# A change to a kernel

A Trainium2 kernel in raw Bass. Each change is traced through the code before it is run; then its result is given, and at the end why.

## The inputs

From the reference program:

~~~python
kernel_name = 'mk_lm_tower_d1_tok_ids1024_r4_026ec1'
~~~

The reference program's inputs, by name, type and shape:

~~~text
x: int32 [2, 1024]
L0_tok_domain_map: int32 [50257]
L0_tok_emb_table: float32 [50257, 256]
L0_tok_W_exp: float32 [8, 32, 256]
L0_tok_W_proj: float32 [8, 256, 32]
L0_attn_Wqkv_w: float32 [768, 256]
L0_attn_Wqkv_b: float32 [768]
L0_attn_out_w: float32 [256, 256]
L0_attn_out_b: float32 [256]
L0_attn_W_static: float32 [16, 16, 16]
L0_attn_Lambda_raw: float32 [16, 16, 16]
L0_attn_Gamma: float32 [16, 16, 16]
L0_ffn_weight: float32 [256, 256]
L0_ffn_bias: float32 [256]
~~~

## The kernel

This version passes the check below. Parts that the changes do not touch are left out, as marked.

~~~python
from contextlib import ExitStack
import numpy as np
import concourse.bass as bass
from concourse import mybir
from concourse.alu_op_type import AluOpType as ALU
F32 = mybir.dt.float32
BF16 = mybir.dt.bfloat16
I32 = mybir.dt.int32
ACT = mybir.ActivationFunctionType
AX = mybir.AxisListType
P = 128
BATCH, SEQ, DIM, HEADS, HD = 2, 1024, 256, 16, 16
TOKENS = BATCH * SEQ
NTILE = TOKENS // P
T = 512
TT = T // P
NC = TOKENS // T
KD = DIM // P
HG = HEADS * HD // P
UNITS = HG * HD
NB = 4
NA = HD // NB
PARTS = 3
NDOM, EXP = 8, 32
ROUND = 12582912.0
QMAX, QEPS, LNEPS = 127.0, 1e-8, 1e-5
LAG = 8
LEAD = 4
NVR, NVG, NU, NZ = 2, 4, 4, 8
FRONT, BACK, OWN = 1, -1, 0
PE_PLAN = [(0, OWN, "q", 1), (5, BACK, "attn", 0), (5.5, BACK, "attn", 1), (7, FRONT, "base_t", 0),
# ... lines 32 to 53 stand in the diff
        for tau, kind, name, half in plan:
            c = phase + kind
            if 0 <= c < NC:
                when = tau + phase * UNITS + lead
                at.setdefault(int(when // 1), []).append((when, name, c, half))
    for tau, name, half in setup:
# ... lines 60 to 72 stand in the diff
        hg, m = divmod(n, HD)
        return c, n, hg, m % NA, m // NA
    with ExitStack() as ctx:
        def sb(name, shape, dt=F32):
            return ctx.enter_context(nc.sbuf_tensor(name, shape, dt))
        def ps(name, shape, dt=F32):
            return ctx.enter_context(nc.psum_tensor(name, shape, dt))
        def sem(name):
            return ctx.enter_context(nc.semaphore(name))
        ids_sb = sb("ids_sb", [P, NTILE], I32)
        wexp = sb("wexp", [P, KD, NDOM * EXP])
        wproj = sb("wproj", [P, KD, DIM])
        wq = sb("wq", [P, KD, DIM])
        wk = sb("wk", [P, KD, DIM])
        wv = sb("wv", [P, KD, DIM])
        wo = sb("wo", [P, HG, DIM])
        wf = sb("wf", [P, KD, DIM])
        wf_parts = sb("wf_parts", [P, PARTS, KD, DIM], BF16)
        bq = sb("bq", [P, HG])
        bk = sb("bk", [P, HG])
        bk4 = sb("bk4", [P, HG])
# ... lines 94 to 106 stand in the diff
        rnd = sb("rnd", [P, 1])
        rnd_neg = sb("rnd_neg", [P, 1])
        dom_i = sb("dom_i", [P, NTILE], I32)
        dom_f = sb("dom_f", [P, NTILE])
        tok = sb("tok", [P, NTILE, DIM])
        emb_t = sb("emb_t", [P, KD, T])
        act_t = sb("act_t", [P, KD, T])
        masked = sb("masked", [P, TT, DIM])
        tmp_f = sb("tmp_f", [P, TT, DIM])
        tmp_b = sb("tmp_b", [P, TT, DIM])
# ... lines 117 to 123 stand in the diff
        vg = sb("vg", [P, NVG, T])
        uu = sb("uu", [P, NU, T])
        state = sb("state", [P, UNITS, T])
        zz = sb("zz", [P, NZ, T])
        bn = sb("bn", [P, 2, TT, 6])
        mv = sb("mv", [P, 2, TT, 2])
        ve = sb("ve", [P, 2, TT])
        sd = sb("sd", [P, 2, TT])
        nr = sb("nr", [P, 2, 4, TT])
        rstd = sb("rstd", [P, 2, TT])
        nmr = sb("nmr", [P, 2, TT])
        am = sb("am", [P, TT])
        xs = sb("xs", [P, TT])
        xinv = sb("xinv", [P, TT])
        wam = sb("wam", [P, KD])
        ws = sb("ws", [P, KD])
        winv = sb("winv", [P, KD])
        vr_ps = ps("vr_ps", [P, NVR, T])
        q_ps = ps("q_ps", [P, HG, T])
        y_ps = ps("y_ps", [P, T])
        scr = ps("scr", [P, 2, T])
        r_ps = ps("r_ps", [P, T])
        scr_two = [scr[:, i, :].rearrange("p (b d) -> p b d", b=2) for i in range(2)]
        scr_bf = [scr[:, i, 0:T // 2].bitcast(BF16).rearrange("p (k t) -> p k t", k=KD) for i in range(2)]
        s_ids = sem("s_ids")
        s_w_tok, s_w_tok2, s_w_qkv, s_w_unit, s_w_back = (sem(n) for n in ("s_w_tok", "s_w_tok2", "s_w_qkv", "s_w_unit", "s_w_back"))
        s_base = [sem(f"s_base{c}") for c in range(NC)]
        s_dom = [sem(f"s_dom{c}") for c in range(NC)]
        s_const = sem("s_const")
        s_cast = sem("s_cast")
        s_sig = sem("s_sig")
        s_ret = sem("s_ret")
        s_full = [sem("s_full0"), sem("s_full1")]
        s_free = [sem("s_free0"), sem("s_free1")]
        s_var = [sem("s_var1"), sem("s_var2")]
# ... lines 159 to 169 stand in the diff
        s_stored = sem("s_stored")
        s_vr = sem("s_vr")
        s_vg = sem("s_vg")
        s_u = sem("s_u")
        s_scan = sem("s_scan")
# ... lines 175 to 180 stand in the diff
            bank, before = use[name, c, h]
            eng.wait_ge(s_full[bank], before + 1)
            return bank
        def taken(eng, name, c, h):
            bank, before = use[name, c, h]
            eng.wait_ge(s_free[bank], before + 1)
        block = ctx.enter_context(nc.Block())
        @block.sync
        def _(sp):
            sp.dma_start(ids_sb[:], ids).then_inc(s_ids, 16)
            for dst, src in ((idf, ident), (wexp, w_exp), (domcol, dom_of_col)):
                sp.dma_start(dst[:], src).then_inc(s_w_tok, 16)
            sp.dma_start(wproj[:], w_proj).then_inc(s_w_tok2, 16)
            for dst, src in ((wv, w_v), (bv, b_v), (wk, w_k), (bk, b_k), (wq, w_q), (bq, b_q)):
# ... lines 195 to 211 stand in the diff
                    sp.dma_start(out_v[2 * c + h], tok[:, TT * c + 2 * h:TT * c + 2 * h + 2, :]).then_inc(s_stored, 16)
            move_v(0)
            for c in range(1, NC):
                if c >= 2:
                    store(c - 2)
                move_v(c)
            store(NC - 2)
            store(NC - 1)
            sp.wait_ge(s_stored, 16 * 2 * NC)
        @block.gpsimd
        def _(pool):
            pool.wait_ge(s_ids, 16)
            def gather(c, t):
                ix = bass.IndirectOffsetOnAxis(ap=ids_sb[:, TT * c + t:TT * c + t + 1], axis=0)
                pool.indirect_dma_start(tok[:, TT * c + t, :], None, table, ix).then_inc(s_base[c], 16)
            def domain(c, t):
# ... lines 228 to 241 stand in the diff
                    pool.wait_ge(s_w_back, 80)
# ... lines 243 to 249 stand in the diff
                    if n == 0:
                        taken(pool, "k", c, 0)
                        taken(pool, "k", c, 1)
                    pool.wait_ge(s_vg, slot + 1)
                    if slot >= NU:
                        pool.wait_ge(s_scan, slot - NU + 1)
                    pool.tensor_tensor(uu[:, slot % NU, :], vg[:, slot % NVG, :], kk[:, c % 2, hg, :],
                                       ALU.mult).then_inc(s_u, 1)
                for name, c, h in pool_at.get(slot, []):
                    stage[name](c, h)
        @block.scalar
        def _(act):
            act.wait_ge(s_w_tok, 48)
# ... lines 263 to 269 stand in the diff
            act.activation(bk4[:], bk[:], ACT.Copy, scale=0.25).then_inc(s_cast, 1)
            act.wait_ge(s_cast, 4)
            def evacuate(name, dst, reader):
                def step(c, h):
                    bank = filled(act, name, c, h)
                    if c >= 1 and reader:
                        filled(act, reader[0], c - 1, h if reader[1] is None else reader[1])
# ... lines 277 to 303 stand in the diff
                    act.wait_ge(s_u, UNITS * (c - 1))
                act.activation(kk[:, c % 2, hg, :], scr[:, bank, :], ACT.Identity, bias=bk4[:, hg:hg + 1],
                               scale=HD ** -0.5).then_inc(s_free[bank], 1)
            def y(c, hg):
                act.wait_ge(s_y, (UNITS * c + HD * (hg + 1)) // NA)
                if c >= 1:
                    filled(act, "attn", c - 1, 1)
                act.activation(y_t[:, hg, :], y_ps[:], ACT.Copy).then_inc(s_yt, 1)
            def sqrt(n):
                def step(c, _):
                    act.wait_ge(s_var[n], c + 1)
                    act.activation(sd[:, n, :], ve[:, n, :], ACT.Sqrt).then_inc(s_sqrt[n], 1)
                return step
            def xhat(n, dst):
                def step(c, _):
                    if n == 0 and c >= 1:
                        filled(act, "xhat_t", c - 1, 1)
                    act.wait_ge(s_rstd[n], c + 1)
                    for t in range(TT):
                        last = act.activation(dst[:, t, :], tok[:, TT * c + t, :], ACT.Identity,
                                              bias=nmr[:, n, t:t + 1], scale=rstd[:, n, t:t + 1])
                    last.then_inc(s_xhat[n], 1)
                return step
            def quant(c, _):
                act.wait_ge(s_amax, c + 1)
                for t in range(TT):
                    last = act.activation(tmp_b[:, t, :], tmp_b[:, t, :], ACT.Identity, bias=rnd[:],
                                          scale=xinv[:, t:t + 1])
                last.then_inc(s_cast, 1)
                act.wait_ge(s_cast, 5 + c)
                if c >= 1:
                    filled(act, "xq_t", c - 1, 1)
                act.activation(xq[:], tmp_b[:], ACT.Identity, bias=rnd_neg[:]).then_inc(s_xq, 1)
            def xq_evac(c, h):
                bank = filled(act, "xq_t", c, h)
                if c >= 1:
# ... lines 340 to 345 stand in the diff
                    last = act.activation(wf[:, k_, :], wf[:, k_, :], ACT.Identity, bias=rnd[:],
                                          scale=winv[:, k_:k_ + 1])
                last.then_inc(s_wq, 1)
            def w_hi(*_):
                for k_ in range(KD):
                    bank = filled(act, "w_t", 0, k_)
                    last = act.activation(wf_parts[:, 0, k_, :], scr[:, bank, 0:DIM], ACT.Copy)
                last.then_inc(s_wq, 1)
            def w_mid(*_):
                taken(act, "w_t", 0, 0)
                taken(act, "w_t", 0, 1)
# ... lines 357 to 365 stand in the diff
                    if slot >= NVG:
                        act.wait_ge(s_u, slot - NVG + 1)
                    n = slot % UNITS
                    act.activation(vg[:, slot % NVG, :], vr_ps[:, slot % NVR, :], ACT.Copy,
                                   scale=gam_sb[:, n:n + 1]).then_inc(s_vg, 1)
                for name, c, h in act_at.get(slot, []):
                    stage[name](c, h)
        @block.vector
        def _(dve):
            chain = [0]
            def link(ins):
                chain[0] += 1
# ... lines 378 to 380 left out
            dve.memset(rnd_neg[:], -ROUND).then_inc(s_const, 1)
            dve.wait_ge(s_sig, 1)
            dve.tensor_scalar(r_ps[:, 0:UNITS], lam_sb[:], -1.0, 1.0, ALU.mult, ALU.add).then_inc(s_ret, 1)
            def mask(c, h):
                if h == 0:
                    dve.wait_ge(s_dom[c], 16 * TT)
                    link(dve.tensor_copy(dom_f[:, TT * c:TT * c + TT], dom_i[:, TT * c:TT * c + TT]))
                bank = filled(dve, "expand", c, h)
                if c >= 1:
                    filled(dve, "masked_t", c - 1, h)
                for i in range(2):
                    t = 2 * h + i
# ... lines 393 to 403 stand in the diff
                    if h == 0:
                        return
                    link(last)
                    for t in range(TT):
                        last = dve.bn_aggr(mv[:, n, t, :], bn[:, n, t, :])
                    link(last)
                    dve.tensor_scalar(ve[:, n, :], mv[:, n, :, 1], LNEPS, None, ALU.add).then_inc(s_var[n], 1)
                return step
            def rsqrt(n):
                def step(c, _):
                    dve.wait_ge(s_sqrt[n], c + 1)
                    r0, sq, vs, fix = (nr[:, n, i, :] for i in range(4))
                    link(dve.reciprocal(r0, sd[:, n, :]))
                    link(dve.tensor_tensor(sq, r0, r0, ALU.mult))
                    link(dve.tensor_tensor(vs, sq, ve[:, n, :], ALU.mult))
                    link(dve.tensor_scalar(fix, vs, -0.5, 1.5, ALU.mult, ALU.add))
                    link(dve.tensor_tensor(rstd[:, n, :], r0, fix, ALU.mult))
                    dve.scalar_tensor_tensor(nmr[:, n, :], mv[:, n, :, 0], -1.0, rstd[:, n, :], ALU.mult,
                                             ALU.mult).then_inc(s_rstd[n], 1)
                return step
            def amax(c, _):
                dve.wait_ge(s_xhat[1], c + 1)
                link(dve.tensor_reduce(am[:], tmp_b[:], AX.X, ALU.max, apply_absolute_value=True))
                link(dve.tensor_scalar(xs[:], am[:], QEPS, 1.0 / QMAX, ALU.max, ALU.mult))
                dve.reciprocal(xinv[:], xs[:]).then_inc(s_amax, 1)
            def finish(c, h):
                bank = filled(dve, "ffn", c, h)
                if h == 0:
                    dve.wait_ge(s_h2b, c + 1)
                for i in range(2):
                    t = 2 * h + i
# ... lines 435 to 440 stand in the diff
                link(dve.tensor_scalar(ws[:], wam[:], QEPS, 1.0 / QMAX, ALU.max, ALU.mult))
                dve.reciprocal(winv[:], ws[:]).then_inc(s_wq, 1)
            def w_deq(*_):
                dve.wait_ge(s_wq, 2)
                for k_ in range(KD):
                    last = dve.tensor_scalar(wf[:, k_, :], wf[:, k_, :], -ROUND, ws[:, k_:k_ + 1], ALU.add, ALU.mult)
                last.then_inc(s_wq, 1)
            def w_res(*_):
                dve.wait_ge(s_wq, 4)
                for k_ in range(KD):
                    bank = filled(dve, "w_t", 0, k_)
                    dve.tensor_tensor(wf[:, k_, :], scr[:, bank, 0:DIM], wf_parts[:, 0, k_, :], ALU.subtract)\
                       .then_inc(s_free[bank], 1)
            def w_lo(*_):
                dve.wait_ge(s_wq, 5)
                dve.tensor_tensor(wf_parts[:, 2], wf[:], wf_parts[:, 1], ALU.subtract).then_inc(s_wq, 1)
            def scan(g):
                c, n, hg, a, b = unit(g)
                dve.wait_ge(s_u, g + 1)
                start = 0.0 if c % (SEQ // T) == 0 else state[:, n, T - 1:T]
                dve.tensor_tensor_scan(state[:, n, :], r_ps[:, n:n + 1].to_broadcast([P, T]), uu[:, g % NU, :],
                                       start, ALU.mult, ALU.add).then_inc(s_scan, 1)
            def product(g):
# ... lines 464 to 476 stand in the diff
                if 0 <= slot < NC * UNITS:
# ... lines 478 to 485 stand in the diff
        def _(pe):
            def scratch(name, c, h):
                bank, before = use[name, c, h]
                if before:
                    pe.wait_ge(s_free[bank], before)
                return bank
            def transposes(name, src, wait, ident_, view):
                def step(c, h):
                    bank = scratch(name, c, h)
                    wait(c, h)
                    for i in range(2):
                        for k_ in range(KD):
                            last = pe.transpose(view[bank][:, k_, P * i:P * i + P],
                                                src(c, 2 * h + i)[:, P * k_:P * k_ + P], ident_[:])
                    last.then_inc(s_full[bank], 1)
                return step
            def token_major(name, weight):
                def step(c, h):
                    bank = scratch(name, c, h)
                    if (name, c, h) == ("corr", 0, 0):
                        pe.wait_ge(s_cast, 3)
                    for i in range(2):
# ... lines 508 to 514 stand in the diff
                def step(c, hg):
                    bank = scratch(name, c, hg)
                    if c == 0:
                        pe.wait_ge(s_w_qkv, 96)
                    for k_ in range(KD):
                        last = pe.matmul(scr[:, bank, :], weight[:, k_, P * hg:P * hg + P], act_t[:, k_, :],
# ... lines 521 to 536 stand in the diff
                bank = scratch("ffn", c, h)
                if c == 0:
                    pe.wait_ge(s_wq, 6)
                taken(pe, "xq_t", c, h)
                for i in range(2):
                    t = 2 * h + i
                    for n in range(PARTS * KD):
                        p, k_ = n // KD, n % KD
                        last = pe.matmul(scr_two[bank][:, i, :], xq_t[:, k_, P * t:P * t + P], wf_parts[:, p, k_, :],
                                         start=(n == 0), stop=(n == PARTS * KD - 1))
                last.then_inc(s_full[bank], 1)
            def w_t(_, k_):
                bank = scratch("w_t", 0, k_)
                pe.wait_ge(s_wq, 3)
                for o in range(KD):
                    last = pe.transpose(scr[:, bank, P * o:P * o + P], wf[:, o, P * k_:P * k_ + P], idf[:])
                last.then_inc(s_full[bank], 1)
            stage = {"base_t": transposes("base_t", lambda c, t: tok[:, TT * c + t, :],
                                          lambda c, h: pe.wait_ge(s_base[c], 16 * TT), idf, scr_two),
                     "expand": token_major("expand", wexp),
                     "masked_t": transposes("masked_t", lambda c, t: masked[:, t, :],
                                            lambda c, h: taken(pe, "expand", c, h), idf, scr_two),
# ... lines 559 to 565 stand in the diff
            operand = {"expand": "base_t", "corr": "masked_t", "v": "xhat_t", "k": "xhat_t", "q": "xhat_t"}
# ... lines 567 to 573 stand in the diff
                  .then_inc(s_vr, 1)
            def collect(g):
# ... lines 576 to 585 stand in the diff
                if slot == 0:
                    pe.wait_ge(s_cast, 4)
                if 0 <= slot < NC * UNITS:
                    spread(slot)
                g = slot - LAG - NA + 1
                if g >= 0 and g % NA == 0 and g < NC * UNITS:
                    collect(g)
                for name, c, h in pe_at.get(slot, []):
                    if name in ("v", "k", "q"):
                        taken(pe, operand[name], c, 0)
                        taken(pe, operand[name], c, 1)
                    elif name in operand:
                        taken(pe, operand[name], c, h)
                    stage[name](c, h)
def kernel(**inputs):
    import concourse.bacc as _bacc
    from concourse.bass_utils import run_bass_kernel_spmd as _run
    def halves(m):
        return m.reshape(KD, P, -1).transpose(1, 0, 2)
    g = {k: np.asarray(v) for k, v in inputs.items()}
    rows = np.arange(DIM).reshape(HG, P // HD, NA, NB).transpose(0, 2, 1, 3).reshape(-1)
    w_qkv, b_qkv = g["L0_attn_Wqkv_w"], g["L0_attn_Wqkv_b"]
    def per_unit(m):
        m = m.reshape(HG, P // HD, NA, NB, HD).transpose(1, 4, 0, 3, 2)
        return m.reshape(P, UNITS)
    h8 = np.arange(P) // HD
    sel_v = np.zeros((PARTS, P // HD, NB, NB, P), np.float32)
    sel_y = np.zeros((P, NB, P // HD, NB), np.float32)
    for b in range(NB):
# ... lines 615 to 622 stand in the diff
        "table": g["L0_tok_emb_table"],
        "w_exp": halves(g["L0_tok_W_exp"].reshape(NDOM * EXP, DIM).T),
        "w_proj": halves(g["L0_tok_W_proj"].transpose(0, 2, 1).reshape(NDOM * EXP, DIM)),
        "w_q": halves(w_qkv[:DIM].T),
        "w_k": halves(w_qkv[DIM:2 * DIM].T),
        "w_v": halves(w_qkv[2 * DIM:][rows].T),
        "b_q": b_qkv[:DIM].reshape(HG, P).T,
        "b_k": b_qkv[DIM:2 * DIM].reshape(HG, P).T,
# ... lines 631 to 644 stand in the diff
    nc = _bacc.Bacc("TRN2", target_bir_lowering=False, num_devices=1)
    args = {}
    for name, a in arrays.items():
        arrays[name] = a = np.ascontiguousarray(a)
        args[name] = nc.dram_tensor(f"in_{name}", a.shape, mybir.dt.from_np(a.dtype), kind="ExternalInput").ap()
    out = nc.dram_tensor("out_h", (BATCH, SEQ, DIM), F32, kind="ExternalOutput").ap()
    tower_kernel(nc, out=out, **args)
    r = _run(nc, [{f"in_{name}": a for name, a in arrays.items()}], core_ids=[0])
    return r.results[0]["out_h"]
~~~

## The check

Each version is built for the chip and then run in the instruction-level simulator with its race detector on. The run must end, and the outputs must be finite and agree with the reference within bounds. A version can fail by a data race, a semaphore race, a deadlock, NaN or inf, wrong values, a read of memory that it has not written, or a refusal by the build. The simulator fills memory that was never written with NaN and refuses most reads of bytes that still belong to an earlier tile.

## Change 1, to the kernel above

~~~diff
--- before.py
+++ after.py
@@ -32,22 +32,22 @@
            (7.5, FRONT, "base_t", 1), (8.5, FRONT, "expand", 0), (9.2, FRONT, "expand", 1), (10, BACK, "xq_t", 0),
            (10.5, BACK, "xq_t", 1), (12, BACK, "ffn", 0), (12.5, BACK, "ffn", 1), (13, FRONT, "masked_t", 0),
            (13.5, FRONT, "masked_t", 1), (14.5, FRONT, "corr", 0), (15.2, FRONT, "corr", 1), (18, FRONT, "xhat_t", 0),
-           (18.5, FRONT, "xhat_t", 1), (19.5, FRONT, "v", 0), (20.5, FRONT, "v", 1), (21.5, FRONT, "k", 0),
-           (22.5, FRONT, "k", 1), (23.5, FRONT, "q", 0)]
-ACT_PLAN = [(1, OWN, "q", 1), (4, BACK, "y", 1), (6.4, BACK, "sqrt2", 0), (7.3, BACK, "xhat2", 0),
+           (18.5, FRONT, "xhat_t", 1), (19.5, FRONT, "v", 0), (20.1, FRONT, "v", 1), (21, FRONT, "v_less", 0), (21.2, FRONT, "v_less", 1), (22, FRONT, "v_less2", 0),
+           (22.2, FRONT, "v_less2", 1), (22.5, FRONT, "k", 0), (23.5, FRONT, "k", 1), (24.5, FRONT, "q", 0)]
+ACT_PLAN = [(1, OWN, "q", 1), (4, BACK, "y", 1), (5.5, BACK, "attn", 0), (6, BACK, "attn", 1), (6.4, BACK, "sqrt2", 0), (7.3, BACK, "xhat2", 0),
             (7.5, FRONT, "base_t", 0), (8, FRONT, "base_t", 1), (9, BACK, "quant", 0), (10.5, BACK, "xq_t", 0),
             (11, BACK, "xq_t", 1), (13.8, FRONT, "masked_t", 0), (14.2, FRONT, "masked_t", 1),
-            (16.4, FRONT, "sqrt1", 0), (17.3, FRONT, "xhat", 0), (18.5, FRONT, "xhat_t", 0),
-            (19, FRONT, "xhat_t", 1), (20, OWN, "y", 0), (20.4, FRONT, "v", 0), (21, FRONT, "v", 1),
-            (21.5, FRONT, "v_hi", 0), (22.2, FRONT, "k", 0), (23.4, FRONT, "k", 1), (23.6, FRONT, "v_mid", 0),
-            (24.5, FRONT, "q", 0)]
-DVE_PLAN = [(6, BACK, "attn", 0), (6.3, BACK, "attn", 1), (7, BACK, "rstd2", 0), (8, BACK, "amax", 0),
+            (15, FRONT, "corr", 0), (15.6, FRONT, "corr", 1), (16.4, FRONT, "sqrt1", 0), (17.3, FRONT, "xhat", 0), (18.5, FRONT, "xhat_t", 0),
+            (19, FRONT, "xhat_t", 1), (20, OWN, "y", 0), (20.4, FRONT, "v_hi", 0), (21, FRONT, "v_hi", 1),
+            (21.5, FRONT, "v_mid", 0), (22, FRONT, "v_mid", 1), (22.5, FRONT, "v_lo", 0), (23, FRONT, "v_lo", 1), (23.2, FRONT, "k", 0), (24.4, FRONT, "k", 1),
+            (25.5, FRONT, "q", 0)]
+DVE_PLAN = [(6, BACK, "stat2", 0), (6.3, BACK, "stat2", 1), (7, BACK, "rstd2", 0), (8, BACK, "amax", 0),
             (9.3, FRONT, "mask", 0), (9.8, FRONT, "mask", 1), (13, BACK, "out", 0), (13.4, BACK, "out", 1),
-            (15.2, FRONT, "corr", 0), (16, FRONT, "corr", 1), (17, FRONT, "rstd1", 0)]
-POOL_PLAN = [(-30, FRONT, "gather", 0), (-29, FRONT, "gather", 1), (-28, FRONT, "gather", 2), (-27, FRONT, "gather", 3), (-25, FRONT, "domain", 0), (-24, FRONT, "domain", 1), (-23, FRONT, "domain", 2), (-22, FRONT, "domain", 3), (9, BACK, "bias", 0), (22, FRONT, "v_res", 0), (24, FRONT, "v_lo", 0)]
+            (15.2, FRONT, "stat1", 0), (16, FRONT, "stat1", 1), (17, FRONT, "rstd1", 0)]
+POOL_PLAN = [(-30, FRONT, "gather", 0), (-29, FRONT, "gather", 1), (-28, FRONT, "gather", 2), (-27, FRONT, "gather", 3), (-25, FRONT, "domain", 0), (-24, FRONT, "domain", 1), (-23, FRONT, "domain", 2), (-22, FRONT, "domain", 3), (9, BACK, "bias", 0)]
 PE_SETUP = [(5, "w_t", 0), (5.5, "w_t", 1)]
-ACT_SETUP = [(4, "w_round", 0), (6, "w_hi", 0), (9, "w_mid", 0)]
-DVE_SETUP = [(3, "w_amax", 0), (5, "w_deq", 0), (7, "w_res", 0), (10, "w_lo", 0)]
+ACT_SETUP = [(10, "bo_hi", 0), (12, "bo_mid", 0), (14, "bo_lo", 0), (4, "w_round", 0), (6, "w_hi", 0), (9, "w_mid", 0)]
+DVE_SETUP = [(11, "bo_less", 0), (13, "bo_less2", 0), (3, "w_amax", 0), (5, "w_deq", 0), (7, "w_res", 0), (10, "w_lo", 0)]
 def calendar(plan, setup, lead):
     at = {}
     for phase in range(-1, NC + 1):
@@ -60,13 +60,13 @@
         at.setdefault(int(tau + lead), []).append((tau + lead, name, 0, half))
     return {slot: [entry[1:] for entry in sorted(todo)] for slot, todo in at.items()}
 def tower_kernel(nc, ids, domain_map, table, w_exp, w_proj, w_q, w_k, w_v, b_q, b_k, b_v, w_o, b_o,
-                 static, lam, gam, w_f, b_f, dom_of_col, ident, first_row, sel_v, sel_y, out):
+                 static, lam, gam, w_f, b_f, dom_of_col, ident, first_rows, sel_v, sel_y, out):
     pe_at = calendar(PE_PLAN, PE_SETUP, LEAD)
     act_at = calendar(ACT_PLAN, ACT_SETUP, LEAD)
     dve_at = calendar(DVE_PLAN, DVE_SETUP, 0)
     pool_at = calendar(POOL_PLAN, [], 0)
     SLOTS = range(-3 * UNITS, (NC + 1) * UNITS)
-    uses = [key for slot in SLOTS for key in pe_at.get(slot, [])]
+    uses = [key for slot in SLOTS for key in pe_at.get(slot, []) if not key[0].startswith("v_less")]
     use = {key: (n % 2, n // 2) for n, key in enumerate(uses)}
     def unit(g):
         c, n = divmod(g, UNITS)
@@ -94,13 +94,17 @@
         bv = sb("bv", [P, HG])
         bo = sb("bo", [P, DIM])
         bf = sb("bf", [P, DIM])
-        wst = sb("wst", [P, UNITS])
+        wst = sb("wst", [P, HG, P])
         lam_sb = sb("lam_sb", [P, UNITS])
         gam_sb = sb("gam_sb", [P, UNITS])
         domcol = sb("domcol", [P, NDOM * EXP])
         idf = sb("idf", [P, P])
         idb = sb("idb", [P, P], BF16)
-        row0 = sb("row0", [P, P])
+        rows32 = sb("rows32", [PARTS * 32, P])
+        rows = sb("rows", [PARTS * 32, P], BF16)
+        bo_part = sb("bo_part", [P, PARTS - 1, DIM], BF16)
+        bo_rows = sb("bo_rows", [PARTS * 32, DIM], BF16)
+        neg_idb = sb("neg_idb", [P, P], BF16)
         selv32 = sb("selv32", [PARTS * 32, NB, P])
         selv = sb("selv", [PARTS * 32, NB, P], BF16)
         sely = sb("sely", [P, NB, 32])
@@ -117,7 +121,7 @@
         xq = sb("xq", [P, TT, DIM], BF16)
         xq_t = sb("xq_t", [P, KD, T], BF16)
         kk = sb("kk", [P, 2, HG, T])
-        vv = sb("vv", [P, HG, T])
+        q_sb = sb("q_sb", [P, HG, T])
         v_part = [sb(f"v_part{p}", [P, HG, T], BF16) for p in range(PARTS)]
         v_rows = sb("v_rows", [PARTS * 32, 2, HG, NA, T], BF16)
         y_t = sb("y_t", [P, HG, T])
@@ -159,11 +163,9 @@
         s_sqrt = [sem("s_sqrt1"), sem("s_sqrt2")]
         s_rstd = [sem("s_rstd1"), sem("s_rstd2")]
         s_xhat = [sem("s_xhat1"), sem("s_xhat2")]
-        s_vhi = sem("s_vhi")
-        s_vres = sem("s_vres")
-        s_vmid = sem("s_vmid")
-        s_vlo = sem("s_vlo")
-        s_vrows = sem("s_vrows")
+        s_vleft = [sem("s_vleft0"), sem("s_vleft1")]
+        s_vpart = [sem("s_vhi"), sem("s_vmid")]
+        s_vrows = [sem(f"s_vrows{p}") for p in range(PARTS)]
         s_amax = sem("s_amax")
         s_xq = sem("s_xq")
         s_h2b = sem("s_h2b")
@@ -175,6 +177,7 @@
         s_z = sem("s_z")
         s_y = sem("s_y")
         s_yt = sem("s_yt")
+        s_bo = sem("s_bo")
         s_wq = sem("s_wq")
         s_dve = sem("s_dve")
         def filled(eng, name, c, h):
@@ -195,17 +198,21 @@
                 sp.dma_start(dst[:], src).then_inc(s_w_qkv, 16)
             for dst, src in ((lam_sb, lam), (gam_sb, gam), (wst, static), (selv32, sel_v), (sely, sel_y)):
                 sp.dma_start(dst[:], src).then_inc(s_w_unit, 16)
-            for dst, src in ((wf, w_f), (wo, w_o), (bo, b_o), (row0, first_row), (bf, b_f)):
+            for dst, src in ((wf, w_f), (wo, w_o), (bo, b_o), (rows32, first_rows), (bf, b_f)):
                 sp.dma_start(dst[:], src).then_inc(s_w_back, 16)
             out_v = out.rearrange("b (c t p) d -> (b c) p t d", c=2 * SEQ // T, p=P)
             def move_v(c):
                 if c >= 2:
                     sp.wait_ge(s_vr, UNITS * (c - 1))
-                for p, ready in enumerate((s_vhi, s_vmid, s_vlo)):
-                    sp.wait_ge(ready, c + 1)
+                for p in range(PARTS):
+                    if p < PARTS - 1:
+                        sp.wait_ge(s_vpart[p], HG * (c + 1))
+                    else:
+                        taken(sp, "v", c, 0)
+                        taken(sp, "v", c, 1)
                     for a in range(NA):
                         sp.dma_start(v_rows[32 * p:32 * p + 32, c % 2, :, a, :],
-                                     v_part[p][32 * a:32 * a + 32, :, :]).then_inc(s_vrows, 16)
+                                     v_part[p][32 * a:32 * a + 32, :, :]).then_inc(s_vrows[p], 16)
             def store(c):
                 for h in range(2):
                     taken(sp, "ffn", c, h)
@@ -228,14 +235,6 @@
                 ix = bass.IndirectOffsetOnAxis(ap=ids_sb[:, TT * c + t:TT * c + t + 1], axis=0)
                 pool.indirect_dma_start(dom_i[:, TT * c + t:TT * c + t + 1], None, domain_map, ix)\
                     .then_inc(s_dom[c], 16)
-            def v_res(c, _):
-                pool.wait_ge(s_vhi, c + 1)
-                pool.tensor_tensor(vv[:], vv[:], v_part[0][:], ALU.subtract).then_inc(s_vres, 1)
-            def v_lo(c, _):
-                pool.wait_ge(s_vmid, c + 1)
-                if c >= 1:
-                    pool.wait_ge(s_vrows, 16 * PARTS * NA * c)
-                pool.tensor_tensor(v_part[2][:], vv[:], v_part[1][:], ALU.subtract).then_inc(s_vlo, 1)
             def bias(c, _):
                 pool.wait_ge(s_xhat[1], c + 1)
                 if c == 0:
@@ -243,7 +242,7 @@
                 h = tok[:, TT * c:TT * c + TT, :]
                 pool.tensor_tensor(h, h, bf[:].rearrange("p (o d) -> p o d", o=1).to_broadcast([P, TT, DIM]),
                                    ALU.add).then_inc(s_h2b, 1)
-            stage = {"gather": gather, "domain": domain, "v_res": v_res, "v_lo": v_lo, "bias": bias}
+            stage = {"gather": gather, "domain": domain, "bias": bias}
             for slot in SLOTS:
                 if 0 <= slot < NC * UNITS:
                     c, n, hg, a, b = unit(slot)
@@ -263,7 +262,8 @@
             act.activation(idb[:], idf[:], ACT.Copy).then_inc(s_cast, 1)
             act.wait_ge(s_w_unit, 80)
             act.activation(lam_sb[:], lam_sb[:], ACT.Sigmoid).then_inc(s_sig, 1)
-            act.activation(selv[:], selv32[:], ACT.Copy).then_inc(s_cast, 1)
+            act.activation(selv[:], selv32[:], ACT.Copy)
+            act.activation(neg_idb[:], idf[:], ACT.Copy, scale=-1.0).then_inc(s_cast, 1)
             act.wait_ge(s_w_tok2, 16)
             act.activation(wproj[:], wproj[:], ACT.Copy, scale=0.1).then_inc(s_cast, 1)
             act.wait_ge(s_w_qkv, 96)
@@ -277,27 +277,29 @@
                     act.activation(dst[:, :, T // 2 * h:T // 2 * (h + 1)], scr_two[bank], ACT.Copy)\
                        .then_inc(s_free[bank], 1)
                 return step
+            def residual(name):
+                def step(c, h):
+                    bank = filled(act, name, c, h)
+                    act.activation(tok[:, TT * c + 2 * h:TT * c + 2 * h + 2, :], scr_two[bank], ACT.Copy)\
+                       .then_inc(s_free[bank], 1)
+                return step
             def q(c, hg):
                 bank = filled(act, "q", c, hg)
                 if c >= 1:
-                    act.wait_ge(s_z, UNITS * (c - 1) + HD * (hg + 1))
+                    act.wait_ge(s_y, (UNITS * (c - 1) + HD * (hg + 1)) // NA)
+                act.activation(q_sb[:, hg, :], scr[:, bank, :], ACT.Identity, bias=bq[:, hg:hg + 1])
                 act.activation(q_ps[:, hg, :], scr[:, bank, :], ACT.Identity, bias=bq[:, hg:hg + 1])\
                    .then_inc(s_free[bank], 1)
-            def v(c, hg):
-                bank = filled(act, "v", c, hg)
-                if c >= 1 and hg == 0:
-                    act.wait_ge(s_vlo, c)
-                act.activation(vv[:, hg, :], scr[:, bank, :], ACT.Identity, bias=bv[:, hg:hg + 1])\
-                   .then_inc(s_free[bank], 1)
-            def v_hi(c, _):
-                taken(act, "v", c, 0)
-                taken(act, "v", c, 1)
-                if c >= 1:
-                    act.wait_ge(s_vrows, 16 * PARTS * NA * c)
-                act.activation(v_part[0][:], vv[:], ACT.Copy).then_inc(s_vhi, 1)
-            def v_mid(c, _):
-                act.wait_ge(s_vres, c + 1)
-                act.activation(v_part[1][:], vv[:], ACT.Copy).then_inc(s_vmid, 1)
+            def v_part_of(p):
+                def step(c, hg):
+                    bank = filled(act, "v", c, hg)
+                    if p:
+                        act.wait_ge(s_vleft[p - 1], HG * c + hg + 1)
+                    if c >= 1 and hg == 0:
+                        act.wait_ge(s_vrows[p], 16 * NA * c)
+                    act.activation(v_part[p][:, hg, :], scr[:, bank, :], ACT.Identity, bias=bv[:, hg:hg + 1])\
+                       .then_inc(s_free[bank] if p == PARTS - 1 else s_vpart[p], 1)
+                return step
             def k(c, hg):
                 bank = filled(act, "k", c, hg)
                 if c >= 2:
@@ -340,6 +342,18 @@
                     filled(act, "ffn", c - 1, h)
                 act.activation(xq_t[:, :, T // 2 * h:T // 2 * (h + 1)], scr_bf[bank], ACT.Copy)\
                    .then_inc(s_free[bank], 1)
+            def bo_hi(*_):
+                act.wait_ge(s_w_back, 80)
+                act.activation(rows[:], rows32[:], ACT.Copy)
+                act.activation(bo_part[:, 0, :], bo[:], ACT.Copy).then_inc(s_bo, 1)
+            def bo_mid(*_):
+                act.wait_ge(s_bo, 2)
+                act.activation(bo_rows[0:32, :], bo_part[0:32, 0, :], ACT.Copy)
+                act.activation(bo_rows[32:64, :], bo[32:64, :], ACT.Copy)
+                act.activation(bo_part[:, 1, :], bo[:], ACT.Copy).then_inc(s_bo, 1)
+            def bo_lo(*_):
+                act.wait_ge(s_bo, 4)
+                act.activation(bo_rows[64:96, :], bo[64:96, :], ACT.Copy).then_inc(s_bo, 1)
             def w_round(*_):
                 act.wait_ge(s_wq, 1)
                 for k_ in range(KD):
@@ -357,9 +371,10 @@
                 act.activation(wf_parts[:, 1], wf[:], ACT.Copy).then_inc(s_wq, 1)
             stage = {"base_t": evacuate("base_t", emb_t, ("corr", None)), "masked_t": evacuate("masked_t", emb_t, None),
                      "xhat_t": evacuate("xhat_t", act_t, ("q", 1)),
-                     "q": q, "v": v, "v_hi": v_hi, "v_mid": v_mid, "k": k, "y": y, "sqrt1": sqrt(0),
+                     "corr": residual("corr"), "attn": residual("attn"),
+                     "q": q, "v_hi": v_part_of(0), "v_mid": v_part_of(1), "v_lo": v_part_of(2), "k": k, "y": y, "sqrt1": sqrt(0),
                      "sqrt2": sqrt(1), "xhat": xhat(0, tmp_f), "xhat2": xhat(1, tmp_b), "quant": quant,
-                     "xq_t": xq_evac, "w_round": w_round, "w_hi": w_hi, "w_mid": w_mid}
+                     "xq_t": xq_evac, "w_round": w_round, "bo_hi": bo_hi, "bo_mid": bo_mid, "bo_lo": bo_lo, "w_hi": w_hi, "w_mid": w_mid}
             for slot in SLOTS:
                 if 0 <= slot < NC * UNITS:
                     act.wait_ge(s_vr, slot + 1)
@@ -393,11 +408,8 @@
                     last = dve.scalar_tensor_tensor(masked[:, t, :], domcol[:], dom_f[:, TT * c + t:TT * c + t + 1],
                                                     scr_two[bank][:, i, :], ALU.is_equal, ALU.mult)
                 last.then_inc(s_free[bank], 1)
-            def residual(n, name):
+            def stats(n, name):
                 def step(c, h):
-                    bank = filled(dve, name, c, h)
-                    x = tok[:, TT * c + 2 * h:TT * c + 2 * h + 2, :]
-                    dve.tensor_tensor(x, x, scr_two[bank], ALU.add).then_inc(s_free[bank], 1)
                     taken(dve, name, c, h)
                     for t in (2 * h, 2 * h + 1):
                         last = dve.bn_stats(bn[:, n, t, :], tok[:, TT * c + t, :])
@@ -435,6 +447,12 @@
                     x = tok[:, TT * c + t, :]
                     last = dve.scalar_tensor_tensor(x, scr_two[bank][:, i, :], xs[:, t:t + 1], x, ALU.mult, ALU.add)
                 last.then_inc(s_free[bank], 1)
+            def bo_less(*_):
+                dve.wait_ge(s_bo, 1)
+                dve.tensor_tensor(bo[:], bo[:], bo_part[:, 0, :], ALU.subtract).then_inc(s_bo, 1)
+            def bo_less2(*_):
+                dve.wait_ge(s_bo, 3)
+                dve.tensor_tensor(bo[:], bo[:], bo_part[:, 1, :], ALU.subtract).then_inc(s_bo, 1)
             def w_amax(*_):
                 dve.wait_ge(s_w_back, 80)
                 link(dve.tensor_reduce(wam[:], wf[:], AX.X, ALU.max, apply_absolute_value=True))
@@ -464,13 +482,13 @@
                 c, n, hg, a, b = unit(g)
                 if n % HD == 0:
                     taken(dve, "q", c, hg)
-                dve.wait_ge(s_scan, g + 1)
+                dve.wait_ge(s_scan, g + 2)
                 if g >= NZ:
-                    dve.wait_ge(s_y, (g - NZ) // NA + 1)
-                dve.scalar_tensor_tensor(zz[:, g % NZ, :], state[:, n, :], wst[:, n:n + 1], q_ps[:, hg, :], ALU.add,
-                                         ALU.mult).then_inc(s_z, 1)
-            stage = {"mask": mask, "corr": residual(0, "corr"), "rstd1": rsqrt(0), "attn": residual(1, "attn"),
-                     "rstd2": rsqrt(1), "amax": amax, "out": finish, "w_amax": w_amax, "w_deq": w_deq,
+                    dve.wait_ge(s_y, (g + 1 - NZ) // NA + 1)
+                q = q_ps[:, hg, :].rearrange("p (o t) -> p o t", o=1).to_broadcast([P, 2, T])
+                dve.tensor_tensor(zz[:, g % NZ:g % NZ + 2, :], state[:, n:n + 2, :], q, ALU.mult).then_inc(s_z, 1)
+            stage = {"mask": mask, "stat1": stats(0, "corr"), "rstd1": rsqrt(0), "stat2": stats(1, "attn"),
+                     "rstd2": rsqrt(1), "amax": amax, "out": finish, "w_amax": w_amax, "bo_less": bo_less, "bo_less2": bo_less2, "w_deq": w_deq,
                      "w_res": w_res, "w_lo": w_lo}
             dve.wait_ge(s_w_tok, 48)
             for slot in SLOTS:
@@ -478,8 +496,8 @@
                     if slot == 0:
                         dve.wait_ge(s_ret, 1)
                     scan(slot)
-                if 0 < slot <= NC * UNITS:
-                    product(slot - 1)
+                if 2 < slot <= NC * UNITS + 1 and slot % 2:
+                    product(slot - 3)
                 for name, c, h in dve_at.get(slot, []):
                     stage[name](c, h)
         @block.tensor
@@ -508,7 +526,9 @@
                         t = 2 * h + i
                         for k_ in range(KD):
                             last = pe.matmul(scr_two[bank][:, i, :], emb_t[:, k_, P * t:P * t + P], weight[:, k_, :],
-                                             start=(k_ == 0), stop=(k_ == KD - 1))
+                                             start=(k_ == 0), stop=(k_ == KD - 1 and name == "expand"))
+                        if name == "corr":
+                            last = pe.matmul(scr_two[bank][:, i, :], idf[:], tok[:, TT * c + t, :], start=False, stop=True)
                     last.then_inc(s_full[bank], 1)
                 return step
             def channel_major(name, weight):
@@ -521,16 +541,34 @@
                                          start=(k_ == 0), stop=(k_ == KD - 1))
                     last.then_inc(s_full[bank], 1)
                 return step
+            def v(c, hg):
+                bank = scratch("v", c, hg)
+                if c == 0:
+                    pe.wait_ge(s_w_qkv, 96)
+                for k_ in range(KD):
+                    last = pe.matmul(scr[:, bank, :], wv[:, k_, P * hg:P * hg + P], act_t[:, k_, :],
+                                     start=(k_ == 0), stop=(k_ == KD - 1))
+                last.then_inc(s_full[bank], 1)
+            def v_less(p):
+                def step(c, hg):
+                    bank, _ = use["v", c, hg]
+                    pe.wait_ge(s_vpart[p], HG * c + hg + 1)
+                    pe.matmul(scr[:, bank, :], neg_idb[:], v_part[p][:, hg, :], start=False, stop=True,
+                              skip_group_check=True).then_inc(s_vleft[p], 1)
+                return step
             def attn(c, h):
                 bank = scratch("attn", c, h)
                 pe.wait_ge(s_yt, HG * (c + 1))
                 if c == 0:
                     pe.wait_ge(s_w_back, 80)
+                    pe.wait_ge(s_bo, 5)
                 for i in range(2):
                     t = 2 * h + i
-                    pe.matmul(scr_two[bank][:, i, :], row0[:], bo[:], start=True, stop=False)
+                    x = scr_two[bank][:, i, :]
+                    pe.matmul(x, rows[:], bo_rows[:], start=True, stop=False)
+                    pe.matmul(x, idf[:], tok[:, TT * c + t, :], start=False, stop=False)
                     for hg in range(HG):
-                        last = pe.matmul(scr_two[bank][:, i, :], y_t[:, hg, P * t:P * t + P], wo[:, hg, :],
+                        last = pe.matmul(x, y_t[:, hg, P * t:P * t + P], wo[:, hg, :],
                                          start=False, stop=(hg == HG - 1))
                 last.then_inc(s_full[bank], 1)
             def ffn(c, h):
@@ -559,7 +597,7 @@
                      "corr": token_major("corr", wproj),
                      "xhat_t": transposes("xhat_t", lambda c, t: tmp_f[:, t, :],
                                           lambda c, h: pe.wait_ge(s_xhat[0], c + 1), idf, scr_two),
-                     "v": channel_major("v", wv), "k": channel_major("k", wk), "q": channel_major("q", wq),
+                     "v": v, "v_less": v_less(0), "v_less2": v_less(1), "k": channel_major("k", wk), "q": channel_major("q", wq),
                      "xq_t": transposes("xq_t", lambda c, t: xq[:, t, :], lambda c, h: pe.wait_ge(s_xq, c + 1),
                                         idb, scr_bf),
                      "attn": attn, "ffn": ffn, "w_t": w_t}
@@ -567,7 +605,8 @@
             def spread(g):
                 c, n, hg, a, b = unit(g)
                 if n == 0:
-                    pe.wait_ge(s_vrows, 16 * PARTS * NA * (c + 1))
+                    for p in range(PARTS):
+                        pe.wait_ge(s_vrows[p], 16 * NA * (c + 1))
                 if g >= NVR:
                     pe.wait_ge(s_vg, g - NVR + 1)
                 pe.matmul(vr_ps[:, g % NVR, :], selv[:, b, :], v_rows[:, c % 2, hg, a, :], start=True, stop=True)\
@@ -576,10 +615,13 @@
                 c, n, hg, a, b = unit(g)
                 if n % HD == 0 and g > 0:
                     pe.wait_ge(s_yt, g // HD)
-                pe.wait_ge(s_z, g + NA)
+                if b == 0:
+                    taken(pe, "q", c, hg)
+                    pe.matmul(y_ps[:], wst[:, hg, :], q_sb[:, hg, :], start=True, stop=True)
+                pe.wait_ge(s_z, (g + NA) // 2)
                 for a in range(NA):
                     last = pe.matmul(y_ps[32 * a:32 * a + 32, :], sely[:, b, :], zz[:, (g + a) % NZ, :],
-                                     start=(b == 0), stop=(b == NB - 1))
+                                     start=False, stop=True, skip_group_check=True)
                 last.then_inc(s_y, 1)
             pe.wait_ge(s_w_tok, 48)
             for slot in SLOTS:
@@ -615,8 +657,13 @@
         for h in range(P // HD):
             sel_v[:, h, b, b, h8 == h] = 1.0
             sel_y[h8 == h, b, h, b] = 1.0
-    first_row = np.zeros((P, P), np.float32)
-    first_row[0] = 1.0
+    first_rows = np.zeros((PARTS * 32, P), np.float32)
+    first_rows[::32] = 1.0
+    static = np.zeros((P // HD, HD, HG, NA, P // HD, NB), np.float32)
+    w = g["L0_attn_W_static"].reshape(HG, P // HD, NA, NB, HD)
+    for h in range(P // HD):
+        static[h, :, :, :, h, :] = w[:, h].transpose(3, 0, 1, 2)
+    static = static.reshape(P, HG, P)
     arrays = {
         "ids": g["x"].reshape(NTILE, P).T,
         "domain_map": g["L0_tok_domain_map"].reshape(-1, 1),
@@ -631,14 +678,14 @@
         "b_v": b_qkv[2 * DIM:][rows].reshape(HG, P).T,
         "w_o": halves(g["L0_attn_out_w"].T[rows]),
         "b_o": np.broadcast_to(g["L0_attn_out_b"], (P, DIM)),
-        "static": per_unit(g["L0_attn_W_static"]),
+        "static": static,
         "lam": per_unit(g["L0_attn_Lambda_raw"]),
         "gam": per_unit(g["L0_attn_Gamma"]),
         "w_f": halves(g["L0_ffn_weight"]),
         "b_f": np.broadcast_to(g["L0_ffn_bias"], (P, DIM)),
         "dom_of_col": np.broadcast_to(np.arange(NDOM * EXP, dtype=np.float32) // EXP, (P, NDOM * EXP)),
         "ident": np.eye(P, dtype=np.float32),
-        "first_row": first_row,
+        "first_rows": first_rows,
         "sel_v": sel_v.reshape(PARTS * 32, NB, P),
         "sel_y": sel_y.reshape(P, NB, 32),
     }
~~~

### Trace

1. Hunks in diff order.
 - Plans: PE gains `v_less`, `v_less2`. ACT takes `attn` and `corr` evacuation and `v_hi/v_mid/v_lo` per half. DVE gets `stat1/stat2` and `bo_less*`. POOL loses `v_res`, `v_lo`.
 - `uses` skips `v_less*`, so those own no scratch use.
 - Buffers: `wst` [P,HG,P]; `rows32`, `rows`, `bo_part`, `bo_rows`, `neg_idb` added; `row0` gone; `q_sb` replaces `vv`.
 - Semaphores: `s_vleft`, `s_vpart`, per-part `s_vrows`, `s_bo`.
 - SP `move_v` waits per part; Pool stages are removed.
 - ACT: `neg_idb`, `residual`, `q` written twice, `v_part_of`, `bo_*`.
 - DVE: `stats`, `bo_less*`, paired `product`, issued at slot g+3.
 - PE: identity adds in `corr` and `attn`, `v`, `v_less`, per-part waits, static matmul in `collect`.
 - Host: `first_rows`, new `static`.

2. Space. All `sb` lines are printed. Seven weights of 2048 B plus `wf_parts` 3072 make 17408. `tok` 16384; `emb_t`, `act_t`, `masked`, `tmp_f`, `tmp_b` 20480; `xq`, `xq_t` 4096; `kk` 8192; `q_sb` 4096; `v_part` 6144; `v_rows` 16384; `y_t` 4096; `vg`, `uu` 16384; `state` 65536; `zz` 16384: running total 195584. Selectors 2048+1024+512 give 199168. `domcol`, `bo`, `bf`, `wst` 4096, `idf` 512, `idb` and `neg_idb` 512, rows 768, `bo_part` and `bo_rows` 1536, `lam`/`gam` 256: 206848. The small arrays are under 1 KiB, about 207.8 thousand bytes. The Trainium skill's SBUF page gives about 208 KiB (212992) usable. It fits. PSUM stays 2+2+1+2+1 = 8 banks.

3. V split. `v(c,0)` on PE is at 23.5, `v(c,1)` at 24.1, `v_less` at 25 and 25.2, `v_less2` at 26 and 26.2, `k` at 26.5 and 27.5. ACT has `v_hi` 24.4, 25; `v_mid` 25.5, 26; `v_lo` 26.5, 27. Could PE write a bank that ACT still reads? `v_less` waits `s_vpart[p]` >= 2c+hg+1, posted by the ACT read itself, and `v_mid` waits `s_vleft[0]` >= 2c+hg+1. Both alternations are closed. Only `v_lo` posts `s_free[bank]`, and `k` waits on it in `scratch`, so no start flag clears the bank between. The value is v, then v−hi, then v−hi−mid, with `bv` added at each read: the parts sum correctly.

4. Can this chain stall? ACT slot 25 needs `spread(25)`, which PE issues before its slot-25 stages. PE slot 26 waits for `v_mid(1)` and `v_lo(0)` at ACT slot 26; ACT got its `s_vr` 27 from `spread(26)` earlier in that PE slot. `v_lo(0)` needs `v_less2(0)`, issued before `k(0)`. `k(1)` in slot 27 needs `v_lo(1)` at ACT slot 27, whose `spread(27)` precedes it and needs only `vg(25)`. No cycle.

5. DMA of the parts. `move_v` issues four DMAs per part on `s_vrows[p]`. For c=1, `v_part_of(p)` waits 64; `spread` at chunk c waits 64(c+1). Could a later chunk's increments fill that count early? The c+1 DMAs of part p follow `v_part_of(p)` for c+1, which itself waited 64(c+1). So the count is complete each time. `v_rows` reuse is held by `s_vr` >= 32(c−1) for c>=2. Part 2 uses `taken(sp,"v",c,·)`, posted by `v_lo`.

6. `neg_idb` and `selv`. `selv` has no increment, but the following `neg_idb` posts `s_cast`; ScalarE is strict FIFO by the PSUM page, and `s_cast` counts remain 1, 2, 3, 4. PE reads `neg_idb` only after `s_vpart`, later on ACT.

7. Paired product. Slot 3 issues g=0, slot 5 g=2, the last at slot 129 is g=126: 64 increments. RAW: `wait_ge(s_scan, g + 2)` covers both units, whose scans are issued by slot g+1. `collect(0)` waits 2 (g=0,2); `collect(124)` waits 64. Reuse: g=8 waits `s_y` >= (9−8)//4+1 = 1; g=12 waits 2. Each frees the whole old quad. Operands: `state` in SBUF and a stride-0 view of `q_ps`; one PSUM input is legal. Even n keeps a pair in one `hg`.

8. Does the later product deadlock? `collect(0)` at PE slot 11 needs products of DVE slots 3 and 5. DVE stops at slot 9 in `mask` for PE slots 12–13; those products are already done. `out` at DVE slot 13 waits for PE 16; `collect(4)` at 15 needs product(6), slot 9. `stat1` at DVE 15–16 waits for ACT 19; `collect(8)` at 19 needs product(10), slot 13. Product(12) at slot 15 needs `collect(4)`, PE slot 15. All close. ACT slot 19 needs `s_u` 16, hence scan 12, present.

9. `q`. ACT's `q(c,1)` sits at slot 5 and waits `s_y` >= 8c, which `collect(28)` of chunk c−1 posts at PE slot 7. Does PE slot 7 need ACT beyond slot 5? `spread(39)` wants `s_vg` >= 38, that is `vg(37)`, issued in ACT slot 37 before the stage; `collect(28)` wants product(30), DVE slot 33, which needs `collect(20)` at PE 31. Closed. That wait also covers PE's reads of `q_sb` and DVE's of `q_ps`. `q_sb` is read after `taken(pe,"q",c,hg)`, and the increment sits on the second, later ACT write.

10. Static term. (state+w)·q becomes state·q plus a matmul. `static[h,:,:,:,h,:]` has shape (HD,HG,NA,NB), matching the transpose; column 32a+4h+b equals the row where `sely` puts h,b. The `b == 0` matmul uses `start=True` over all 128 partitions, so later `start=False` writes accumulate in every quadrant. `s_yt` >= g//HD precedes it, so ACT's read of `y_ps` is done. `wst` arrived before `s_cast` 4, through `s_w_unit` 80.

11. Residuals. `idf[:]` times `tok` adds the token rows. `corr` reads gathered bytes; PE waited `s_base[c]` in `base_t`. Could ACT overwrite `tok` too soon? `filled` requires both `i` groups finished. DVE `stats` reads after `taken`. For `attn`, PE's `tok` read follows `s_yt` >= 2(c+1), later on ACT than the `corr` write. Within a bank, half 0's group ends before half 1's start flag. Scratch alternation: `base_t(0)` at 11 waits `attn(0)` freed at ACT 9; `corr` at 18.5 waits `masked_t` at ACT 17; no stall.

12. Bias parts. `s_bo`: hi gives 1, `bo_less` 2, mid 3, `bo_less2` 4, `bo_lo` 5, each waiting for the one before. ACT slots are 14, 16, 18; DVE slots 11, 13. DVE waiting at 11 for ACT 14 needs `s_u` 11, so scan 7: available; DVE 13 for ACT 16 needs scan 9. Rows 0, 32 and 64 of `bo_rows` hold hi, mid, lo; `rows` has ones there and zeros elsewhere, and all 96 rows are written. PE waits `s_bo` 5.

13. Weighing. No ordering gap, cycle, stale byte or algebra fault came out. The riskiest new access is the PE's in-place subtraction in a bank ACT reads between, closed by `pe.wait_ge(s_vpart[p], HG * c + hg + 1)` and its `s_vleft` counterpart. What remains is the builder's acceptance of mixed-dtype groups and `skip_group_check`, which the Trainium skill does not say. The forecast is a pass.

Verdict before the run: it passes the check (chance of passing: 83 in 100).

### Result

The version passed the check.

## Why change 1 passed

A near version deadlocked:

~~~text
DeadlockException: Deadlock detected!
simulate(): machine quiescent with 17 timeline(s) still parked — deadlock:
  core 0 I-1440: parked on SemWait { wait: SyncWait { sync_type: semaphore, id: 144, ant_name: Some("s_u"), wait_mode: sem_ge_imm, wait_value: Some(1), wait_reg: None }, receive_overhead_ns: 7 }
  core 0 I-209: parked on SemWait { wait: SyncWait { sync_type: semaphore, id: 120, ant_name: Some("s_free0"), wait_mode: sem_ge_imm, wait_value: Some(7), wait_reg: None }, receive_overhead_ns: 8 }
[cut]
~~~

From that version to this one (the hunks that bear on the fault; 3 others are left out):

~~~diff
--- before.py
+++ after.py
@@ -295,6 +293,7 @@
             def v_part_of(p):
                 def step(c, hg):
-                    bank, _ = use["v", c, hg]
-                    act.wait_ge((s_v, s_vleft_hi, s_vleft)[p], HG * c + hg + 1)
+                    bank = filled(act, "v", c, hg)
+                    if p:
+                        act.wait_ge(s_vleft[p - 1], HG * c + hg + 1)
                     if c >= 1 and hg == 0:
                         act.wait_ge(s_vrows[p], 16 * NA * c)
@@ -550,11 +549,11 @@
                     last = pe.matmul(scr[:, bank, :], wv[:, k_, P * hg:P * hg + P], act_t[:, k_, :],
                                      start=(k_ == 0), stop=(k_ == KD - 1))
-                last.then_inc(s_v, 1)
-            def v_less(p, left):
+                last.then_inc(s_full[bank], 1)
+            def v_less(p):
                 def step(c, hg):
                     bank, _ = use["v", c, hg]
                     pe.wait_ge(s_vpart[p], HG * c + hg + 1)
                     pe.matmul(scr[:, bank, :], neg_idb[:], v_part[p][:, hg, :], start=False, stop=True,
-                              skip_group_check=True).then_inc(left, 1)
+                              skip_group_check=True).then_inc(s_vleft[p], 1)
                 return step
             def attn(c, h):
~~~

The place most open to a break is the scratch bank count. `uses` drops only `v_less*`, so each V tile still takes a number in `use`, and `filled` waits `s_full[bank]` at `before + 1`. The code's rule is that every counted use must post `s_full` once. Here `v` ends with `last.then_inc(s_full[bank], 1)`; the `v_less` matmuls, which are uncounted, post `s_vleft`.

The near version's `v` posted `s_v` instead. For chunk 0 the bank 0 uses are `base_t`, `expand`, `masked_t`, `corr`, `xhat_t`, `v`, `k`, `q`, each with half or `hg` 0, with `before` 0 to 7. Without the V post, `s_full[0]` reaches 6 after `k`, yet ACT's `k` needs 7. ACT therefore never posts the seventh `s_free[0]`.

That matches the message. I-209 is parked on `s_free0` at 7, a count for which both Pool's `taken(pool, "k", 0, 0)` and PE's `scratch("q", 0, 0)` wait; the printed line does not name the engine. I-1440 is parked on `s_u` at 1, the wait in `scan(0)`, since no unit can start. ACT's own park is not among the printed lines, so its wait on `s_full[0]` is likely rather than shown. `filled(act, "v", c, hg)` in `v_part_of` now takes its readiness from the same counter.

On a chip. No chip run of this version is shown, and a pass in the simulator leaves that open.

The trace in hindsight. The forecast was right. Steps 3 and 4 decided it, with the write, read and subtract alternation on the V bank and its slots. They did not recount `s_full`: of the two bank counters step 3 followed only `s_free[bank]`, and no step checked that `v` still posts `s_full` once for its place in `uses`. That is the line the near version lacked, so the main risk was closed only in part. The pass settles the doubt left in step 13: the build accepts these mixed-dtype groups and `skip_group_check`.

To carry over. When a tile's stages are reworked in a kernel whose semaphore targets come from a list of uses, check that each entry still in the list posts its full and its free semaphore exactly once, and that dropped entries post neither.
